# A change to a kernel

A Trainium2 kernel in raw Bass. Each change is traced through the code before it is run; then its result is given, and at the end why.

## The inputs

From the reference program:

~~~python
kernel_name = 'mk_audio_tower_d1_tok_audfeat768_r4_c40f69'
~~~

The reference program's inputs, by name, type and shape:

~~~text
x: float32 [64, 256, 192]
L0_tok_Wq: float32 [8, 16]
L0_tok_bq: float32 [8]
L0_tok_Wkv: float32 [16, 16]
L0_tok_bkv: float32 [8]
L0_attn_Wq: float32 [192, 768]
L0_attn_Wk: float32 [192, 192]
L0_attn_Wv: float32 [192, 192]
L0_attn_Wo: float32 [768, 192]
L0_ffn_in_weight: float32 [768, 192]
L0_ffn_in_bias: float32 [768]
L0_ffn_out_weight: float32 [768, 192]
~~~

## The kernel

This version passes the check below. Parts that the changes do not touch are left out, as marked.

~~~python
from contextlib import ExitStack
import numpy as np
import concourse.bass as bass
from concourse import mybir
ALU = mybir.AluOpType
ACT = mybir.ActivationFunctionType
F32 = mybir.dt.float32
F32R = mybir.dt.float32r
BF16 = mybir.dt.bfloat16
AX_X = mybir.AxisListType.X
P = 128
D = 192
D2 = D - P
DP = 2 * P
T = 16
T2 = T // 2
NH, NKV, HD = 12, 3, 64
REP = NH // NKV
DQ, DKV = NH * HD, NKV * HD
NW = DQ + 2 * P + DKV
V_COLS = slice(NW - DP, NW)
V_OF = DP - DKV
PROJ = (3, 0, 1, 2)
HID = 768
NM = HID // P
SCALE = float(np.float32((HD * 4 / 12) ** -0.5))
TOK_SCALE = float(np.float32(1.0) / np.sqrt(np.float32(D)))
EPS = 1e-5
HEADS = (0, 4, 1, 5, 2, 6, 3, 7, 8, 10, 9, 11)
SLOT = {h: h if h < 8 else (8, 9, 10, 11)[h - 8] for h in range(NH)}
SCORE_ORDER = (8, 4, 9, 5, 0, 6, 1, 7, 2, 10, 3, 11)
BANK_ENDS = (7, 3, 11)
GROUPS = (1, 0, 2)
B32 = 32
NB = P // B32
PIECES = ((0, 8), (8, 4))
NEG = -1e30
HEAD_ROWS = [16 * r + i + 32 * u for r in range(2) for u in range(2) for i in range(16)]
GELU_ORDER = (4, 5, 0, 1, 2, 3)
SWAP = [(i + 16) % 32 for i in range(32)]
# ... lines 41 to 46 left out
    blk = (token[:, None] // T2 == row[None, :] // T2)
    def lanes(low, high, factor):
        rows = (np.concatenate([low, high], 1)[token] * np.float32(factor)).astype(np.float32).T[HEAD_ROWS]
        return np.concatenate([rows, rows], 0)
# ... lines 51 to 57 left out
def program(nc, x, w_tok, b_tok, bq_row, w_att1, w_att2, wo, w_in1, w_in2, b_in, w_out,
            c_ident, c_rope_kc, c_rope_ks, c_rope_qc, c_rope_qs, c_mask, c_blk, out):
    NSEQ = x.shape[0]
    NP = NSEQ // 2
    with ExitStack() as ctx:
        def sb(name, shape, dt=F32):
            return ctx.enter_context(nc.sbuf_tensor(name, shape, dt))
        def sem(name):
            return ctx.enter_context(nc.semaphore(name))
        RING = [ctx.enter_context(nc.psum_tensor(f"ring{a}", [P, 1536], F32)) for a in range(2)]
        B6 = ctx.enter_context(nc.psum_tensor("bank6", [P, 512], F32))
        B7 = ctx.enter_context(nc.psum_tensor("bank7", [P, 512], F32))
        TOK_QK, TOK_REST = RING[1][:, 0:512], RING[1][:, 512:512 + DP]
        TOK_VQ = (B7[:, 0:2 * D], RING[1][:, 1024:1024 + 2 * D])
        TOK_S, TOK_AT, TOK_H = RING[1][:, 512 + DP:1024], B7[:, 0:DP], RING[0][:, 512:512 + 2 * D]
        HIDDEN = (RING[0][:, 1024:1536], B6[:], RING[1][:, 512:1024])
        ATT_Y, ATT_Y0 = RING[1][:, 1024:1024 + D], B6[:, 0:D]
        LAST_T, LAST_Y = (B7[:], RING[1][:, 0:512], B7[:]), B7[:, 0:D]
        FFN_Y, FFN_Y_END = B6[:, 0:2 * D], RING[0][:, 512:512 + 2 * D]
        FIRST_T = (B6[:], B7[:], RING[0][:, 1024:1536])
        V_MM = RING[0][:, 1024:1536].rearrange("p (a c) -> p a c", a=2)
        ident = sb("ident", [P, P])
        rope_kc, rope_ks, rope_qc, rope_qs = (sb(n, [P, P]) for n in ("rope_kc", "rope_ks", "rope_qc", "rope_qs"))
        smask, blk = sb("smask", [P, P]), sb("blk", [P, P // 2])
        half_neg, warm = sb("half_neg", [P, 2]), sb("warm", [P, 2])
        still = sb("still", [P, 2 * D])
        wrep = sb("wrep", [P, 3, T2])
        bd_qk, bd_vqv = sb("bd_qk", [P, P]), sb("bd_vqv", [P, 3, P // 2])
        bqk_row, bias_rows = sb("bqk_row", [P, DP]), sb("bias_rows", [P, 2])
        bias_sc = sb("bias_sc", [P, 1])
        w_raw1, w_raw2 = sb("w_raw1", [P, NW]), sb("w_raw2", [P, NW])
        WH1, WL1, W2S = (sb(n, [P, NW], F32R) for n in ("WH1", "WL1", "W2S"))
# ... lines 90 to 92 left out
        b_hid, wout_sb = sb("b_hid", [P, NM]), sb("wout_sb", [P, NM, D])
# ... lines 94 to 101 left out
        st1, mv1, ve1, rs1 = sb("st1", [P, 2, 6]), sb("mv1", [P, 2, 2]), sb("ve1", [P, 2]), sb("rs1", [P, 2])
        xn = sb("xn", [P, 2, DP])
        XH, XL = sb("XH", [P, 2, 2, P], F32R), sb("XL", [P, 2, 2, P], F32R)
        rot_c, rot_s, qkT = (sb(n, [P, 4, 2, 2, P]) for n in ("rot_c", "rot_s", "qkT"))
        m_neg, e_sum, e_rcp = (sb(n, [P, 2, NH]) for n in ("m_neg", "e_sum", "e_rcp"))
        E, EB, ET = (sb(n, [P, 2, NH * P]) for n in ("E", "EB", "ET"))
        v_tok, v_late, OT = sb("v_tok", [P, 2, DKV]), sb("v_late", [P, DKV]), sb("OT", [P, 2, DQ])
        h2, h2_kept = sb("h2", [P, 2, D]), sb("h2_kept", [P, 2, D])
        st2, mv2, ve2, rs2 = sb("st2", [P, 2, 6]), sb("mv2", [P, 2, 2]), sb("ve2", [P, 2]), sb("rs2", [P, 2])
        hn, off2 = sb("hn", [P, 2, DP]), sb("off2", [P, 1])
        HH, HL = sb("HH", [P, 2, 2, P], F32R), sb("HL", [P, 2, 2, P], F32R)
        G, out_sb = sb("G", [P, NM, 2 * P]), sb("out_sb", [P, 2, D])
        s_const, s_w1, s_w2, s_w3 = sem("s_const"), sem("s_w1"), sem("s_w2"), sem("s_w3")
        s_scaled, s_bd, s_hi, s_lo, s_zero, s_warm = (
            sem(n) for n in ("s_scaled", "s_bd", "s_hi", "s_lo", "s_zero", "s_warm"))
        s_warm_exp, s_padded, s_still, s_low = sem("s_warm_exp"), sem("s_padded"), sem("s_still"), sem("s_low")
        pool_passed, dve_passed = sem("pool_passed"), sem("dve_passed")
        x_loaded = sem("x_loaded")
        qkT_mm, s_mm, aT_mm, h_mm = (sem(n) for n in ("qkT_mm", "s_mm", "aT_mm", "h_mm"))
        vq_mm = sem("vq_mm")
        tqk_out, s_masked, s_max = (sem(n) for n in ("tqk_out", "s_masked", "s_max"))
        t_exp, t_rcp, t_norm = sem("t_exp"), sem("t_rcp"), sem("t_norm")
        aT_out, vq_out, h_out = sem("aT_out"), sem("vq_out"), sem("h_out")
        ln1_st, ln1_mv, ln1_ve, ln1_rs, xn_out = (
            sem(n) for n in ("ln1_st", "ln1_mv", "ln1_ve", "ln1_rs", "xn_out"))
# ... lines 127 to 139 left out
        y_mm, h2_out, h2_copied = sem("y_mm"), sem("h2_out"), sem("h2_copied")
# ... lines 141 to 145 left out
        gelu_out = sem("gelu_out")
        ffn_mm, res_out, stored = sem("ffn_mm"), sem("res_out"), sem("stored")
        x_dram = x.rearrange("s (i r) d -> s r i d", i=2)
        spill = nc.dram_tensor("spill", (2, P, NH * P), F32, kind="Internal").ap()
        block = ctx.enter_context(nc.Block())
        def need(eng, s, value):
            if not isinstance(value, int) or value > 0:
                eng.wait_ge(s, value)
        def wait_apart(eng, passed, *waits):
            for s, v in waits:
                need(eng, s, v)
            eng.sem_inc(passed, 1)
        def run(eng, step):
            step(-1, False, True, False, False)
            step(0, True, True, False, False)
            step(1, True, True, True, False)
            with eng.Fori(2, NP - 1) as p:
                step(p, True, True, True, True)
            step(NP - 1, True, False, True, True)
            step(NP, False, False, True, True)
            step(NP + 1, False, False, False, True)
        @block.sync
        def _(sp):
            def load(n):
                for a in range(2):
                    rows = x_dram[bass.ds(2 * n + a, 1)].rearrange("o r i d -> (o r) i d")
                    sp.dma_start(x_sb[:, :, a, :], rows).then_inc(x_loaded, 16)
                    sp.dma_start(x2_sb[:, :, a * D2:(a + 1) * D2], rows[:, :, P:D]).then_inc(x_loaded, 16)
            def blocks_moved(a, q):
                for k, (s0, heads) in enumerate(PIECES):
                    c = slice(s0 * P, (s0 + heads) * P)
                    sp.wait_ge(blocks_out, 6 * q + 3 * a + 2 + k)
                    need(sp, filled[k], 64 * (2 * (q - 1) + a + 1))
                    sp.dma_start(spill[a, :, c], EB[:, a, c]).then_inc(spilled[k], 16)
                for k, (s0, heads) in enumerate(PIECES):
                    c = slice(s0 * P, (s0 + heads) * P)
                    need(sp, pv_mm, 4 * (q - 1) + 2 * a + k + 1)
                    sp.wait_ge(spilled[k], 16 * (2 * q + a + 1))
                    for j in range(NB):
                        sp.dma_start(ET[j * B32:(j + 1) * B32, a, c].rearrange("r (i e) -> r i e", i=NB),
                                     spill[a, :, c].rearrange("(i r) (j e) -> j r i e", i=NB, j=NB)[j]
                                     ).then_inc(filled[k], 16)
            def load_ahead(n):
                sp.wait_ge(s_mm, n)
                load(n)
            def store(n):
                sp.wait_ge(res_out, n + 1)
                for k in range(2):
                    sp.dma_start(out[bass.ds(2 * n, 2), k * D2:(k + 1) * D2].rearrange("a r d -> r a d"),
                                 out_sb[(1 - k) * D2:(2 - k) * D2]).then_inc(stored, 16)
            def step(p, att, ffn, fin, more):
                if ffn and not (isinstance(p, int) and p == NP):
                    blocks_moved(1, p - 1)
                if more:
                    load_ahead(p + 2)
                if isinstance(p, int) and p == 0:
                    for k in range(2):
                        sp.sem_inc(spilled[k], 16)
                        sp.sem_inc(filled[k], 64)
                elif att:
                    blocks_moved(0, p)
                if fin:
                    store(p - 2)
            load(0)
            for dst, src in ((smask, c_mask), (ident, c_ident), (rope_kc, c_rope_kc), (rope_ks, c_rope_ks),
                             (rope_qc, c_rope_qc), (rope_qs, c_rope_qs)):
                sp.dma_start(dst[:], src).then_inc(s_const, 16)
            step(-1, False, False, False, True)
            step(0, True, False, False, True)
            step(1, True, True, False, True)
            with sp.Fori(2, NP - 2) as p:
                step(p, True, True, True, True)
            step(NP - 2, True, True, True, False)
            step(NP - 1, True, True, True, False)
            step(NP, False, True, True, False)
            step(NP + 1, False, False, True, False)
            sp.wait_ge(stored, 32 * NP)
        @block.scalar
        def _(act):
            for dst, src in ((wrep[:].rearrange("p j s -> p (j s)"), w_tok), (blk[:], c_blk), (bias_rows[:], b_tok),
                             (bqk_row[:, 0:P], bq_row)):
                act.dma_start(dst, src).then_inc(s_w1, 16)
            act.wait_ge(s_zero, 1)
            act.wait_ge(s_warm_exp, 1)
            nc.scalar.activation(warm[:, 1:2], half_neg[:, 0:1], ACT.Exp).then_inc(s_warm_exp, 1)
            act.wait_ge(x_loaded, 64)
            for dst, src in ((w_raw1, w_att1), (w_raw2, w_att2)):
                act.dma_start(dst[:], src).then_inc(s_w2, 16)
            for dst, src in ((win_raw[:, 0:HID], w_in1), (win_raw[:, HID:2 * HID], w_in2), (b_hid[:], b_in),
                             (wo_sb[:], wo.rearrange("(m r) d -> r m d", r=P)),
                             (wout_sb[:], w_out.rearrange("(m r) d -> r m d", r=P))):
                act.dma_start(dst, src).then_inc(s_w3, 16)
            def step(p, att, tok, ffn, fin):
                n = p + 1
                att_first = isinstance(p, int) and p == 0
                def score_exp(a, k):
                    g = GROUPS[k]
                    act.wait_ge(max_out, 6 * p + 3 * a + k + 1)
                    for s in range(REP * g, REP * (g + 1)):
                        last = nc.scalar.activation(E[:, a, s * P:(s + 1) * P], RING[a][:, s * P:(s + 1) * P], ACT.Exp,
                                                    bias=m_neg[:, a, s:s + 1], accum_out=e_sum[:, a, s:s + 1])
                    last.then_inc(exp_out, 1)
                def heads_out(q):
                    for b, c in enumerate((slice(0, 512), slice(512, DQ))):
                        heads = (c.stop - c.start) // P
                        act.wait_ge(pv_mm, 4 * q + b + 1)
                        nc.scalar.copy(OT[:, 0, c].rearrange("p (h i c) -> p h i c", h=heads, i=NB),
                                       RING[0][:, c].rearrange("p (i h c) -> p h i c", h=heads, i=NB)).then_inc(OT_out, 1)
                def tok_vq(i):
                    act.wait_ge(vq_mm, 2 * n + i + 1)
                    for k, (dst, bias) in enumerate(((t_v, bias_rows[:, 1:2]), (t_q, bias_sc[:]))):
                        r0 = (i ^ k) * (P // 2)
                        rows = slice(r0, r0 + P // 2)
                        nc.scalar.activation(dst[rows], TOK_VQ[i][rows].rearrange("p (a d) -> p a d", a=2),
                                             ACT.Identity, bias=bias[rows]).then_inc(vq_out, 1)
                def first_copied(k):
                    g = GROUPS[k]
                    s0, heads = PIECES[g // 2]
                    h0 = REP * g - s0
                    act.wait_ge(first_mm, k + 1)
                    nc.scalar.copy(
                        ET[:, 0, s0 * P:(s0 + heads) * P].rearrange("p (i h c) -> p h i c", i=NB, h=heads)[:, h0:h0 + REP],
                        FIRST_T[k].rearrange("p (h i c) -> p h i c", h=REP, i=NB)).then_inc(first_out, 1)
                if att and not att_first:
                    act.wait_ge(s_warm_exp, p + 1)
                    nc.scalar.activation(warm[:, 1:2], half_neg[:, 0:1], ACT.Exp).then_inc(s_warm_exp, 1)
                if ffn:
                    act.wait_ge(ln2_off, p)
                    need(act, hT_mm, p - 1)
                    nc.scalar.activation(hn[:, 0, 0:D], h2[:, 0, :], ACT.Identity, scale=rs2[:, 0:1], bias=off2[:])
                    nc.scalar.activation(hn[:, 0, D:DP], h2[:, 0, P:D], ACT.Identity, scale=rs2[:, 0:1],
                                         bias=off2[:]).then_inc(hn_out[0], 1)
                if att:
                    act.wait_ge(h_out, p + 1)
                    need(act, h2_out, 2 * p - 1)
                    nc.scalar.copy(h_cur[0][:], h_next[:, 0, :]).then_inc(h_kept[0], 1)
                    nc.scalar.copy(h_wait[:], h_next[:, 1, :]).then_inc(h_moved, 1)
                if tok:
                    if isinstance(p, int) and p == -1:
                        act.wait_ge(s_scaled, 4)
                    tok_vq(0)
                    tok_vq(1)
                    if isinstance(p, int) and p == -1:
                        act.wait_ge(s_w2, 16 * 2)
                        nc.scalar.copy(WH1[:], w_raw1[:]).then_inc(s_hi, 1)
                    act.wait_ge(s_max, n + 1)
                    for a in range(2):
                        nc.scalar.activation(t_e[:, a, :], t_s[:, a, :], ACT.Exp, bias=t_neg[:, a:a + 1],
# ... lines 294 to 300 left out
                if tok:
                    act.wait_ge(aT_mm, n + 1)
                    nc.scalar.copy(t_aT[:].rearrange("p a c -> p (a c)"), TOK_AT).then_inc(aT_out, 1)
                if att_first:
# ... lines 305 to 310 left out
                if att:
                    act.wait_ge(v_out, p + 1)
                    need(act, pv_mm, 4 * p)
                    nc.scalar.copy(v_late[:], v_tok[:, 1]).then_inc(v_kept, 1)
                    act.wait_ge(h_moved, p + 1)
                    need(act, h2_out, 2 * p)
                    nc.scalar.copy(h_cur[1][:], h_wait[:]).then_inc(h_kept[1], 1)
                if ffn:
                    act.wait_ge(hT_mm, p)
                    nc.scalar.copy(HH[:].rearrange("p c a t -> p (c a t)"), B7[:]).then_inc(HH_out, 1)
                if att_first:
# ... lines 322 to 328 left out
                if tok:
                    act.wait_ge(xT_mm, n + 1)
                    nc.scalar.copy(XH[:].rearrange("p c a t -> p (c a t)"), B7[:]).then_inc(XH_out, 1)
                    if isinstance(p, int) and p == -1:
                        act.wait_ge(s_w3, 16 * 5)
                        nc.scalar.copy(FH1[:], win_raw[:, 0:HID]).then_inc(s_hi, 1)
                        nc.scalar.copy(F2S[:], win_raw[:, HID:2 * HID]).then_inc(s_hi, 1)
                if att_first:
                    score_exp(1, 1)
                    score_exp(1, 2)
                if ffn:
                    act.wait_ge(s_warm, p)
                    nc.scalar.activation(warm[:, 0:1], warm[:, 0:1], ACT.Gelu).then_inc(s_warm, 1)
                    for m in GELU_ORDER if att else range(NM):
                        act.wait_ge(hid_mm, 3 * (p - 1) + m // 2 + 1)
                        nc.scalar.activation(G[:, m, :], HIDDEN[m // 2][:, (m % 2) * DP:(m % 2 + 1) * DP], ACT.Gelu,
                                             bias=b_hid[:, m:m + 1]).then_inc(gelu_out, 1)
            run(act, step)
        @block.gpsimd
        def _(pool):
            nc.gpsimd.memset(half_neg[:], -0.5).then_inc(s_zero, 1)
            nc.gpsimd.memset(warm[:, 0:1], 0.0).then_inc(s_warm, 1)
            nc.gpsimd.memset(warm[:, 1:2], 0.0).then_inc(s_warm_exp, 1)
            nc.gpsimd.memset(still[:], 0.0).then_inc(s_still, 1)
            def step(p, att, tok, ffn, fin):
                n = p + 1
                def rstd2(done, a):
                    wait_apart(pool, pool_passed, (ln2_mv, done))
                    nc.gpsimd.tensor_scalar(ve2[:, a:a + 1], mv2[:, a, 1:2], EPS, None, ALU.add).then_inc(ln2_ve, 1)
                    pool.wait_ge(ln2_ve, done)
                    nc.gpsimd.tensor_tensor(rs2[:, a:a + 1], ve2[:, a:a + 1], half_neg[:, 0:1],
                                            ALU.pow).then_inc(ln2_rs, 1)
                    if a == 0:
                        wait_apart(pool, pool_passed, (ln2_rs, done))
                        nc.gpsimd.tensor_scalar(off2[:], mv2[:, a, 0:1], rs2[:, a:a + 1], -1.0,
                                                ALU.mult, ALU.mult).then_inc(ln2_off, 1)
                def rotated(a, i, done):
                    b = PROJ[i]
                    pool.wait_ge(rot_out, 4 * p + i + 1)
                    sin = (rope_ks if b == 3 else rope_qs)[:].rearrange("p (o t) -> p o t", o=1).broadcast_to([P, 2, P])
                    nc.gpsimd.tensor_tensor(rot_s[:, b, :, a], rot_s[:, b, :, a], sin, ALU.mult).then_inc(sin_out, 1)
                    pool.wait_ge(sin_out, 8 * p + done)
                    nc.gpsimd.tensor_tensor(qkT[:, b, :, a], rot_c[:, b, :, a], rot_s[:, b, :, a],
                                            ALU.add).then_inc(q_out, 1)
                def probs(a, k, q):
                    g = GROUPS[k]
                    pool.wait_ge(rcp_out, 6 * q + 3 * a + k + 1)
                    e = E[:, a, 512 * g:512 * (g + 1)].rearrange("p (h k) -> p h k", h=REP)
                    r = e_rcp[:, a, REP * g:REP * (g + 1)].rearrange("p (h o) -> p h o", o=1).broadcast_to([P, REP, P])
                    nc.gpsimd.tensor_tensor(e, e, r, ALU.mult).then_inc(prob_out, 1)
                if ffn:
                    rstd2(2 * p - 1, 0)
                if att:
                    need(pool, sc_mm, 6 * p)
                    for i in range(4):
                        rotated(0, i, i + 1)
                    for i in range(4):
                        rotated(1, i, i + 5)
                if att and not (isinstance(p, int) and p == 0):
                    probs(0, 1, p)
                    probs(0, 2, p)
                if ffn:
                    rstd2(2 * p, 1)
                    wait_apart(pool, pool_passed, (h2_out, 2 * p), (res_out, p - 1))
                    nc.gpsimd.tensor_copy(h2_kept[:], h2[:]).then_inc(h2_copied, 1)
                if isinstance(p, int) and p == -1:
                    pool.wait_ge(s_hi, 2)
                    nc.gpsimd.tensor_tensor(W2S[D2:P, :], w_raw2[D2:P, :], W2S[D2:P, :].bitcast(F32),
                                            ALU.subtract).then_inc(s_low, 1)
                    pool.wait_ge(s_low, 1)
                if tok:
                    wait_apart(pool, pool_passed, (ln1_mv, 2 * n + 2))
                    nc.gpsimd.tensor_scalar(ve1[:], mv1[:, :, 1], EPS, None, ALU.add).then_inc(ln1_ve, 1)
                    pool.wait_ge(ln1_ve, n + 1)
                    nc.gpsimd.tensor_tensor(rs1[:], ve1[:], half_neg[:], ALU.pow).then_inc(ln1_rs, 1)
                if att:
                    for k in range(NKV):
                        probs(1, k, p)
                if isinstance(p, int) and p == -1:
                    pool.wait_ge(s_hi, 4)
                    nc.gpsimd.tensor_tensor(F2S[D2:P, :], win_raw[D2:P, HID:2 * HID], F2S[D2:P, :].bitcast(F32),
                                            ALU.subtract).then_inc(s_low, 1)
                    pool.wait_ge(s_low, 2)
            run(pool, step)
        @block.vector
        def _(dve):
            for a in range(2):
                nc.vector.memset(qT2[(1 - a) * D2:(2 - a) * D2, a, :], 0.0).then_inc(s_padded, 1)
            dve.wait_ge(s_w1, 16 * 4)
            nc.vector.tensor_scalar(wrep[:, 0, :], wrep[:, 0, :], TOK_SCALE, None, ALU.mult).then_inc(s_scaled, 1)
            nc.vector.tensor_scalar(bias_sc[:], bias_rows[:, 0:1], TOK_SCALE, None, ALU.mult).then_inc(s_scaled, 1)
            nc.vector.tensor_scalar(bqk_row[:, 0:P], bqk_row[:, 0:P], TOK_SCALE, None, ALU.mult).then_inc(s_scaled, 1)
            nc.vector.memset(bqk_row[:, P:DP], 0.0).then_inc(s_scaled, 1)
            dve.wait_ge(s_scaled, 4)
            blk_v = blk[:].rearrange("p (b s) -> p b s", s=T2)
            for j, dst in ((0, bd_qk[:, 0:P // 2]), (1, bd_qk[:, P // 2:P]),
                           (2, bd_vqv[:, 0]), (0, bd_vqv[:, 1]), (2, bd_vqv[:, 2])):
                nc.vector.tensor_tensor(dst.rearrange("p (b s) -> p b s", s=T2), blk_v,
                                        wrep[:, j:j + 1, :].broadcast_to([P, 8, T2]), ALU.mult).then_inc(s_bd, 1)
            def attention_lo():
                dve.wait_ge(s_hi, 1)
                nc.vector.tensor_tensor(WL1[:], w_raw1[:], WH1[:].bitcast(F32), ALU.subtract).then_inc(s_lo, 1)
            def ffn_lo():
                dve.wait_ge(s_hi, 3)
                nc.vector.tensor_tensor(FL1[:], win_raw[:, 0:HID], FH1[:].bitcast(F32), ALU.subtract).then_inc(s_lo, 1)
            def stats(src, st, mv, a, s_st, s_mv, done):
                nc.vector.bn_stats(st[:, a, :], src[:, a, :]).then_inc(s_st, 1)
                wait_apart(dve, dve_passed, (s_st, done))
                nc.vector.bn_aggr(mv[:, a, :], st[:, a, :]).then_inc(s_mv, 1)
            def normalise(src, mean_var, rs, dst, a):
                nc.vector.tensor_scalar(dst[:, a, 0:D], src[:, a, :], mean_var[:, a, 0:1], rs[:, a:a + 1],
                                        ALU.subtract, ALU.mult)
                return nc.vector.tensor_scalar(dst[:, a, D:DP], src[:, a, P:D], mean_var[:, a, 0:1], rs[:, a:a + 1],
                                               ALU.subtract, ALU.mult)
            def step(p, att, tok, ffn, fin):
                n = p + 1
                att_first = isinstance(p, int) and p == 0
                att_last = isinstance(p, int) and p == NP - 1
                def rotate(i):
                    b = PROJ[i]
                    if i == 0:
                        need(dve, q_out, 8 * p)
                    dve.wait_ge(qk_mm, 4 * p + i + 1)
                    src = RING[0][:, 512 * (i % 2):512 * (i % 2 + 1)]
                    cos = (rope_kc if b == 3 else rope_qc)[:].rearrange("p (o t) -> p o t", o=1).broadcast_to([P, 4, P])
                    nc.vector.tensor_tensor(rot_c[:, b].rearrange("p c a t -> p (c a) t"),
                                            src.rearrange("p (x t) -> p x t", t=P), cos, ALU.mult)
                    nc.vector.stream_shuffle(rot_s[:, b].rearrange("p c a t -> p (c a t)"), src, SWAP).then_inc(rot_out, 1)
                def v_out_of_psum():
                    need(dve, v_kept, p)
                    need(dve, pv_mm, 4 * (p - 1) + 2)
                    dve.wait_ge(v_mm, p + 1)
                    nc.vector.tensor_copy(v_tok[:], V_MM[:, :, V_OF:DP]).then_inc(v_out, 1)
                def key_max(a, which):
                    for k in which:
                        g = GROUPS[k]
                        dve.wait_ge(sc_mm, 6 * p + 3 * a + k + 1)
                        nc.vector.tensor_reduce(
                            m_neg[:, a, REP * g:REP * (g + 1)],
                            RING[a][:, 512 * g:512 * (g + 1)].rearrange("p (h k) -> p h k", k=P),
                            AX_X, ALU.max, negate=True).then_inc(max_out, 1)
                def blocks_turned(a, k, q):
                    g = GROUPS[k]
# ... lines 472 to 482 left out
                def sums_inverted(a, k, q):
                    g = GROUPS[k]
                    dve.wait_ge(exp_out, 6 * q + 3 * a + k + 1)
                    own = slice(REP * g, REP * (g + 1))
                    nc.vector.reciprocal(e_rcp[:, a, own], e_sum[:, a, own]).then_inc(rcp_out, 1)
                def normalised(k, q):
                    g = GROUPS[k]
                    dve.wait_ge(rcp_out, 6 * q + k + 1)
                    e = E[:, 0, 512 * g:512 * (g + 1)].rearrange("p (h k) -> p h k", h=REP)
                    r = e_rcp[:, 0, REP * g:REP * (g + 1)].rearrange("p (h o) -> p h o", o=1).broadcast_to([P, REP, P])
                    nc.vector.tensor_tensor(e, e, r, ALU.mult).then_inc(norm_out, 1)
                def last_copied(k):
                    g = GROUPS[k]
                    s0, heads = PIECES[g // 2]
                    h0 = REP * g - s0
                    dve.wait_ge(last_mm, k + 1)
                    nc.vector.tensor_copy(
                        ET[:, 1, s0 * P:(s0 + heads) * P].rearrange("p (i h c) -> p h i c", i=NB, h=heads)[:, h0:h0 + REP],
                        LAST_T[k].rearrange("p (h i c) -> p h i c", h=REP, i=NB)).then_inc(last_out, 1)
                def heads_out(q, ring=RING[1]):
                    for b, c in enumerate((slice(0, 512), slice(512, DQ))):
                        heads = (c.stop - c.start) // P
                        dve.wait_ge(pv_mm, 4 * q + 2 + b + 1)
                        nc.vector.tensor_copy(OT[:, 1, c].rearrange("p (h i c) -> p h i c", h=heads, i=NB),
                                              ring[:, c].rearrange("p (i h c) -> p h i c", h=heads, i=NB)
                                              ).then_inc(OT1_out, 1)
                def attention_added(a, done):
                    dve.wait_ge(y_mm, done)
                    if a == 0:
                        need(dve, hn_out[0], (done - 1) // 2 if isinstance(done, int) else p)
                    y = ATT_Y
                    if att_first and a == 0:
                        y = ATT_Y0
                    if a == 1 and not att:
                        y = LAST_Y
                    nc.vector.tensor_tensor(h2[:, a, :], y, h_cur[a][:], ALU.add).then_inc(h2_out, 1)
                def attention_stats(a, done):
                    dve.wait_ge(h2_out, done)
                    stats(h2, st2, mv2, a, ln2_st, ln2_mv, done)
                def ffn_result():
                    dve.wait_ge(ffn_mm, 2 * (p - 1))
                    need(dve, stored, 32 * (p - 2))
                    dve.wait_ge(h2_copied, p - 1)
                    y = FFN_Y_END if isinstance(p, int) and p == NP + 1 else FFN_Y
                    nc.vector.tensor_tensor(out_sb[:], y.rearrange("p (a d) -> p a d", a=2), h2_kept[:],
                                            ALU.add).then_inc(res_out, 1)
                def x_lo():
                    dve.wait_ge(XH_out, n + 1)
                    nc.vector.tensor_tensor(XL[:].rearrange("p c a t -> p (c a t)"), B7[:],
                                            XH[:].rearrange("p c a t -> p (c a t)").bitcast(F32),
                                            ALU.subtract).then_inc(XL_out, 1)
                def h_added():
                    dve.wait_ge(h_mm, n + 1)
                    need(dve, h_moved, n)
                    nc.vector.tensor_tensor(h_next[:], TOK_H.rearrange("p (a d) -> p a d", a=2), t_q[:],
                                            ALU.add).then_inc(h_out, 1)
                def h_stats():
                    dve.wait_ge(h_out, n + 1)
                    for a in range(2):
                        nc.vector.bn_stats(st1[:, a, :], h_next[:, a, :]).then_inc(ln1_st, 1)
                    wait_apart(dve, dve_passed, (ln1_st, 2 * n + 2))
                    for a in range(2):
                        nc.vector.bn_aggr(mv1[:, a, :], st1[:, a, :]).then_inc(ln1_mv, 1)
                def x_normalised():
                    dve.wait_ge(ln1_rs, n + 1)
                    need(dve, xT_mm, n)
                    for a in range(2):
                        normalise(h_next, mv1, rs1, xn, a).then_inc(xn_out, 1)
# ... lines 551 to 559 left out
                if tok:
                    dve.wait_ge(qkT_mm, n + 1)
                    if isinstance(p, int) and p == -1:
                        dve.wait_ge(s_bd, 5)
                    nc.vector.tensor_tensor(qkT1[:], TOK_QK.rearrange("p (a c) -> p a c", a=2),
                                            bqk_row[:].rearrange("p (o c) -> p o c", o=1).broadcast_to([P, 2, DP]), ALU.add)
                    for a in range(2):
                        own = slice(a * D2, (a + 1) * D2)
                        nc.vector.tensor_tensor(qT2[own, a, :], TOK_REST[own, 0:P], bqk_row[own, 0:P], ALU.add)
                    nc.vector.tensor_copy(kT2[:], TOK_REST[:, P:DP]).then_inc(tqk_out, 1)
                if att:
                    v_out_of_psum()
                if tok:
# ... lines 573 to 575 left out
                    nc.vector.tensor_tensor(t_s[:], TOK_S.rearrange("p (a c) -> p a c", a=2),
                                            smask[:].rearrange("p (o c) -> p o c", o=1).broadcast_to([P, 2, P]),
                                            ALU.add).then_inc(s_masked, 1)
                    dve.wait_ge(s_masked, n + 1)
                    nc.vector.tensor_reduce(t_neg[:], t_s[:], AX_X, ALU.max, negate=True).then_inc(s_max, 1)
                if att:
                    key_max(0, (0,))
                if tok:
# ... lines 584 to 587 left out
                    nc.vector.tensor_tensor(t_a[:], t_e[:], t_rs[:].rearrange("p (a o) -> p a o", o=1).broadcast_to([P, 2, P]),
                                            ALU.mult).then_inc(t_norm, 1)
                    if isinstance(p, int) and p == -1:
                        attention_lo()
# ... lines 592 to 621 left out
                if ffn:
                    dve.wait_ge(ln2_rs, 2 * p)
                    need(dve, hT_mm, p - 1)
                    normalise(h2, mv2, rs2, hn, 1).then_inc(hn_out[1], 1)
                if tok and not att_first:
                    h_added()
                if att:
                    key_max(1, (0,))
                if att_first:
                    x_normalised()
                if ffn:
                    dve.wait_ge(HH_out, p)
                    nc.vector.tensor_tensor(HL[:].rearrange("p c a t -> p (c a t)"), B7[:],
                                            HH[:].rearrange("p c a t -> p (c a t)").bitcast(F32),
                                            ALU.subtract).then_inc(HL_out, 1)
                if fin:
                    ffn_result()
                if att:
                    key_max(1, (1,))
                if tok and not att_first:
                    h_stats()
                if att:
                    key_max(1, (2,))
                    sums_inverted(1, 0, p)
                if tok and not att_first:
                    x_normalised()
                if att_first:
                    x_lo()
# ... lines 650 to 674 left out
        def _(pe):
            def group(out_ap, terms):
                for i, (lhsT, rhs) in enumerate(terms):
                    last = nc.tensor.matmul(out_ap, lhsT, rhs, start=(i == 0), stop=(i == len(terms) - 1))
                return last
            def step(p, att, tok, ffn, fin):
# ... lines 681 to 685 left out
                def qk_projected(i):
# ... lines 687 to 692 left out
                    for half in range(2):
                        c = slice((2 * b + half) * P, (2 * b + half + 1) * P)
                        for k, (w, r) in enumerate(((WH1, xh[0]), (WL1, xh[0]), (W2S, xh[1]), (WH1, xl[0]), (W2S, xl[1]))):
                            if i == 0 and half == 0 and k == 3:
                                pe.wait_ge(XL_out, p + 1)
                            last = nc.tensor.matmul(RING[0][:, 512 * (i % 2) + half * DP:512 * (i % 2) + (half + 1) * DP],
                                                    w[:, c], r, start=(k == 0), stop=(k == 4))
                    last.then_inc(qk_mm, 1)
                def v_projected():
                    if fin:
                        pe.wait_ge(gelu_out, 6 * (p - 2) + 4)
                    for a in range(2):
                        last = group(V_MM[:, a], [(t[:, k, a], w[:, V_COLS]) for t, k, w in
                                                  ((XH, 0, WH1), (XH, 0, WL1), (XH, 1, W2S), (XL, 0, WH1), (XL, 1, W2S))])
                    last.then_inc(v_mm, 1)
                def ffn_second(a, q, ms=range(NM)):
                    for m in ms:
                        if ends and q == NP - 1:
                            pe.wait_ge(gelu_out, 6 * q + m + 1)
                        elif m == 0:
                            pe.wait_ge(gelu_out, 6 * q + 6)
                        y = FFN_Y_END if ends and q == NP - 1 else FFN_Y
                        last = nc.tensor.matmul(y[:, a * D:(a + 1) * D], G[:, m, a * P:(a + 1) * P], wout_sb[:, m, :],
                                                start=(m == 0), stop=(m == NM - 1))
                    if NM - 1 in ms:
                        last.then_inc(ffn_mm, 1)
                def scores(a):
                    pe.wait_ge(q_out, 8 * p + 4 * a + 4)
                    if a == 0:
                        pe.wait_ge(v_out, p + 1)
                    elif tok:
                        pe.wait_ge(s_masked, n + 1)
                    for h in SCORE_ORDER:
                        if a == 1 and h == 8:
                            need(pe, h2_out, 2 * p)
                        t, half = divmod(HEADS.index(h), 2)
                        if h == 10:
# ... lines 730 to 767 left out
                def first_probs_turned(k):
                    g = GROUPS[k]
                    pe.wait_ge(norm_out, k + 1)
                    for h in range(REP):
                        c = slice((REP * g + h) * P, (REP * g + h + 1) * P)
                        last = nc.tensor.transpose(FIRST_T[k][:, h * P:(h + 1) * P], E[:, 0, c], ident[:])
                    last.then_inc(first_mm, 1)
                def last_probs_turned(k):
                    g = GROUPS[k]
                    pe.wait_ge(prob_out, 5 * p + 3 + k - 2)
                    if k == 2:
                        pe.wait_ge(last_out, 1)
                    for h in range(REP):
                        c = slice((REP * g + h) * P, (REP * g + h + 1) * P)
                        last = nc.tensor.transpose(LAST_T[k][:, h * P:(h + 1) * P], E[:, 1, c], ident[:])
                    last.then_inc(last_mm, 1)
                def kept_warm(count):
                    for _ in range(count):
                        nc.tensor.matmul(B6[:, 0:2 * D], still[:, 0:P], still[:], start=True, stop=True)
# ... lines 787 to 812 left out
                def tok_qk():
                    pe.wait_ge(x_loaded, 64 * (n + 1))
                    if ffn:
                        pe.wait_ge(exp_out, 6 * p)
                    if fin:
                        pe.wait_ge(gelu_out, 6 * (p - 2) + 2)
                    for i in range(2):
                        dst = TOK_REST.rearrange("p (b c) -> p b c", b=4)[:, qk_columns[i]]
                        nc.tensor.matmul(dst, x2_sb[:, i], bd_qk[:], start=True, stop=True)
                    for i in range(2):
                        for a in range(2):
                            dst = TOK_QK[:, a * DP:(a + 1) * DP].rearrange("p (b c) -> p b c", b=4)[:, qk_columns[i]]
                            last = nc.tensor.matmul(dst, x_sb[:, i, a, 0:P], bd_qk[:], start=True, stop=True)
                    last.then_inc(qkT_mm, 1)
                def tok_vq():
                    need(pe, h2_out, 2 * p - 1)
                    for i, bank in enumerate(TOK_VQ):
                        nc.tensor.matmul(bank, bd_vqv[:, i:i + 2].rearrange("p b c -> p (b c)"),
                                         x_sb[:, i].rearrange("p a d -> p (a d)"), start=True, stop=True).then_inc(vq_mm, 1)
                def tok_scores():
                    if isinstance(p, int) and p == -1:
                        pe.wait_ge(s_padded, 2)
                    pe.wait_ge(tqk_out, n + 1)
                    for a in range(2):
                        last = group(TOK_S[:, a * P:(a + 1) * P], (
                            (qkT1[:, a, 0:P], qkT1[:, a, P:DP]), (qT2[:, a], kT2[:])))
                    last.then_inc(s_mm, 1)
                def tok_probs_turned():
                    if first == "tok":
                        pe.wait_ge(s_const, 16 * 6)
                    pe.wait_ge(t_norm, n + 1)
                    for a in range(2):
                        last = nc.tensor.transpose(TOK_AT[:, a * P:(a + 1) * P], t_a[:, a, :], ident[:])
                    last.then_inc(aT_mm, 1)
                def tok_h():
                    if att:
                        pe.wait_ge(exp_out, 6 * p + 1)
                    pe.wait_ge(aT_out, n + 1)
                    for a in range(2):
                        last = nc.tensor.matmul(TOK_H[:, a * D:(a + 1) * D], t_aT[:, a, :], t_v[:, a, :],
                                                start=True, stop=True)
                    last.then_inc(h_mm, 1)
                def x_turned():
                    for a in range(2):
                        pe.wait_ge(xn_out, 2 * n + a + 1)
                        for c in range(2):
                            last = nc.tensor.transpose(B7[:, (2 * c + a) * P:(2 * c + a + 1) * P],
                                                       xn[:, a, c * P:(c + 1) * P], ident[:])
                    last.then_inc(xT_mm, 1)
                def hn_turned():
                    pe.wait_ge(hn_out[0], p)
                    pe.wait_ge(hn_out[1], p)
                    if tok:
                        pe.wait_ge(aT_out, n + 1)
                    else:
                        pe.wait_ge(XL_out, NP)
                    for c in range(2):
                        for a in range(2):
                            last = nc.tensor.transpose(B7[:, (2 * c + a) * P:(2 * c + a + 1) * P],
                                                       hn[:, a, c * P:(c + 1) * P], ident[:])
                    last.then_inc(hT_mm, 1)
                def output(a, q):
# ... lines 875 to 879 left out
                    elif last_pair:
                        pe.wait_ge(last_out, 3)
                    else:
                        pe.wait_ge(h2_out, 2 * q + 1)
                    y = ATT_Y0 if first == "att" else ATT_Y
                    if a == 1 and last_pair:
                        y = LAST_Y
                    for t in range(6):
                        if t % 4 == 0:
                            pe.wait_ge(OT_out if a == 0 else OT1_out, 2 * q + t // 4 + 1)
                        last = nc.tensor.matmul(y, OT[:, a, t * P:(t + 1) * P], wo_sb[:, t, :],
                                                start=(t == 0), stop=(t == 5))
                    last.then_inc(y_mm, 1)
                if first == "tok":
                    pe.wait_ge(s_still, 1)
                    kept_warm(2)
                    pe.wait_ge(s_bd, 5)
                if first == "att":
                    pe.wait_ge(s_lo, 1)
                    pe.wait_ge(s_low, 1)
                if att:
                    qk_projected(0)
                    qk_projected(1)
                if tok:
                    tok_qk()
                if att:
                    qk_projected(2)
                    qk_projected(3)
                if tok:
# ... lines 909 to 961 left out
def laid_out(x, tok_Wq, tok_bq, tok_Wkv, tok_bkv, Wq, Wk, Wv, Wo, in_weight, in_bias, out_weight):
# ... lines 963 to 967 left out
    return {
        "x": x,
        "w_tok": np.tile(np.concatenate([tok_Wq.T, tok_Wkv.T], axis=1), (P // T, 1)),
        "b_tok": np.tile(np.stack([tok_bq, tok_bkv], axis=1), (P // T2, 1)),
        "bq_row": np.tile(tok_bq[None, :], (P, P // T2)),
# ... lines 973 to 978 left out
_INS = ["x", "L0_tok_Wq", "L0_tok_bq", "L0_tok_Wkv", "L0_tok_bkv", "L0_attn_Wq", "L0_attn_Wk", "L0_attn_Wv",
        "L0_attn_Wo", "L0_ffn_in_weight", "L0_ffn_in_bias", "L0_ffn_out_weight"]
def kernel(**inputs):
# ... lines 982 to 988 left out
    for name, a in list(given.items()) + list(const_tables().items()):
        a = _np.ascontiguousarray(a)
        arrays[f"in_{name}_dram"] = a
        args.append(nc.dram_tensor(f"in_{name}_dram", a.shape, _mybir.dt.from_np(a.dtype), kind="ExternalInput").ap())
    out = nc.dram_tensor("out_dram", (64, 128, 192), _mybir.dt.float32, kind="ExternalOutput").ap()
# ... lines 994 to 997 left out
~~~

## The check

Each version is built for the chip and then run in the instruction-level simulator with its race detector on. The run must end, and the outputs must be finite and agree with the reference within bounds. A version can fail by a data race, a semaphore race, a deadlock, NaN or inf, wrong values, a read of memory that it has not written, or a refusal by the build. The simulator fills memory that was never written with NaN and refuses most reads of bytes that still belong to an earlier tile. The race detector takes semaphore waits and drains, with what follows from them, as order. Queue order serves between TensorE's matmuls and transposes, except in the row-tile case below; on another engine it does not order a compute instruction's write after an earlier compute instruction's read, whatever the distance. It also counts as data races, when nothing orders them, two engines on one PSUM bank and 32-partition quadrant, reads included; two matmuls from different row tiles of one tiling mode into one bank and quadrant; and two Pool instructions in which different Q7 cores both read or both write the same 16 partitions, the cores being counted from each operand's start partition. A wait on an engine's compute instruction covers its earlier compute instructions. Most reads of SBUF or PSUM bytes last written under another tensor's name are refused, padding included.

## Change 1, to the kernel above

~~~diff
--- before.py
+++ after.py
@@ -111,6 +111,7 @@
         hn, off2 = sb("hn", [P, 2, DP]), sb("off2", [P, 1])
         HH, HL = sb("HH", [P, 2, 2, P], F32R), sb("HL", [P, 2, 2, P], F32R)
         G, out_sb = sb("G", [P, NM, 2 * P]), sb("out_sb", [P, 2, D])
+        s_w0, s_res, s_last, s_last_act = sem("s_w0"), sem("s_res"), sem("s_last"), sem("s_last_act")
         s_const, s_w1, s_w2, s_w3 = sem("s_const"), sem("s_w1"), sem("s_w2"), sem("s_w3")
         s_scaled, s_bd, s_hi, s_lo, s_zero, s_warm = (
             sem(n) for n in ("s_scaled", "s_bd", "s_hi", "s_lo", "s_zero", "s_warm"))
@@ -188,6 +189,11 @@
             def load_ahead(n):
                 sp.wait_ge(s_mm, n)
                 load(n)
+            def store_last(k):
+                for a in range(2):
+                    sp.wait_ge(s_res, a + 1)
+                    sp.dma_start(out[2 * NP - 2 + a, k * D2:(k + 1) * D2],
+                                 out_sb[(1 - k) * D2:(2 - k) * D2, a]).then_inc(s_last, 16)
             def store(n):
                 sp.wait_ge(res_out, n + 1)
                 for k in range(2):
@@ -206,6 +212,8 @@
                     blocks_moved(0, p)
                 if fin:
                     store(p - 2)
+            for dst, src in ((wrep[:].rearrange("p j s -> p (j s)"), w_tok), (blk[:], c_blk)):
+                sp.dma_start(dst, src).then_inc(s_w0, 16)
             load(0)
             for dst, src in ((smask, c_mask), (ident, c_ident), (rope_kc, c_rope_kc), (rope_ks, c_rope_ks),
                              (rope_qc, c_rope_qc), (rope_qs, c_rope_qs)):
@@ -218,12 +226,13 @@
             step(NP - 2, True, True, True, False)
             step(NP - 1, True, True, True, False)
             step(NP, False, True, True, False)
-            step(NP + 1, False, False, True, False)
-            sp.wait_ge(stored, 32 * NP)
+            store_last(0)
+            sp.wait_ge(stored, 32 * (NP - 1))
+            sp.wait_ge(s_last, 16 * 2)
+            sp.wait_ge(s_last_act, 16 * 2)
         @block.scalar
         def _(act):
-            for dst, src in ((wrep[:].rearrange("p j s -> p (j s)"), w_tok), (blk[:], c_blk), (bias_rows[:], b_tok),
-                             (bqk_row[:, 0:P], bq_row)):
+            for dst, src in ((bqk_row[:, 0:P], bq_row), (bias_rows[:], b_tok)):
                 act.dma_start(dst, src).then_inc(s_w1, 16)
             act.wait_ge(s_zero, 1)
             act.wait_ge(s_warm_exp, 1)
@@ -344,6 +353,9 @@
                         nc.scalar.activation(G[:, m, :], HIDDEN[m // 2][:, (m % 2) * DP:(m % 2 + 1) * DP], ACT.Gelu,
                                              bias=b_hid[:, m:m + 1]).then_inc(gelu_out, 1)
             run(act, step)
+            for a in range(2):
+                act.wait_ge(s_res, a + 1)
+                act.dma_start(out[2 * NP - 2 + a, D2:2 * D2], out_sb[0:D2, a]).then_inc(s_last_act, 16)
         @block.gpsimd
         def _(pool):
             nc.gpsimd.memset(half_neg[:], -0.5).then_inc(s_zero, 1)
@@ -414,17 +426,19 @@
         def _(dve):
             for a in range(2):
                 nc.vector.memset(qT2[(1 - a) * D2:(2 - a) * D2, a, :], 0.0).then_inc(s_padded, 1)
-            dve.wait_ge(s_w1, 16 * 4)
+            dve.wait_ge(s_w0, 16 * 2)
             nc.vector.tensor_scalar(wrep[:, 0, :], wrep[:, 0, :], TOK_SCALE, None, ALU.mult).then_inc(s_scaled, 1)
-            nc.vector.tensor_scalar(bias_sc[:], bias_rows[:, 0:1], TOK_SCALE, None, ALU.mult).then_inc(s_scaled, 1)
-            nc.vector.tensor_scalar(bqk_row[:, 0:P], bqk_row[:, 0:P], TOK_SCALE, None, ALU.mult).then_inc(s_scaled, 1)
-            nc.vector.memset(bqk_row[:, P:DP], 0.0).then_inc(s_scaled, 1)
-            dve.wait_ge(s_scaled, 4)
+            dve.wait_ge(s_scaled, 1)
             blk_v = blk[:].rearrange("p (b s) -> p b s", s=T2)
             for j, dst in ((0, bd_qk[:, 0:P // 2]), (1, bd_qk[:, P // 2:P]),
                            (2, bd_vqv[:, 0]), (0, bd_vqv[:, 1]), (2, bd_vqv[:, 2])):
                 nc.vector.tensor_tensor(dst.rearrange("p (b s) -> p b s", s=T2), blk_v,
                                         wrep[:, j:j + 1, :].broadcast_to([P, 8, T2]), ALU.mult).then_inc(s_bd, 1)
+            dve.wait_ge(s_w1, 16 * 2)
+            nc.vector.tensor_scalar(bias_sc[:], bias_rows[:, 0:1], TOK_SCALE, None, ALU.mult).then_inc(s_scaled, 1)
+            nc.vector.tensor_scalar(bqk_row[:, 0:P], bqk_row[:, 0:P], TOK_SCALE, None, ALU.mult).then_inc(s_scaled, 1)
+            nc.vector.memset(bqk_row[:, P:DP], 0.0).then_inc(s_scaled, 1)
+            dve.wait_ge(s_scaled, 4)
             def attention_lo():
                 dve.wait_ge(s_hi, 1)
                 nc.vector.tensor_tensor(WL1[:], w_raw1[:], WH1[:].bitcast(F32), ALU.subtract).then_inc(s_lo, 1)
@@ -519,12 +533,17 @@
                 def attention_stats(a, done):
                     dve.wait_ge(h2_out, done)
                     stats(h2, st2, mv2, a, ln2_st, ln2_mv, done)
+                def last_result(a):
+                    dve.wait_ge(ffn_mm, 2 * NP - 1 + a)
+                    need(dve, stored, 32 * (NP - 1))
+                    dve.wait_ge(h2_copied, NP)
+                    nc.vector.tensor_tensor(out_sb[:, a], FFN_Y_END[:, a * D:(a + 1) * D], h2_kept[:, a],
+                                            ALU.add).then_inc(s_res, 1)
                 def ffn_result():
                     dve.wait_ge(ffn_mm, 2 * (p - 1))
                     need(dve, stored, 32 * (p - 2))
                     dve.wait_ge(h2_copied, p - 1)
-                    y = FFN_Y_END if isinstance(p, int) and p == NP + 1 else FFN_Y
-                    nc.vector.tensor_tensor(out_sb[:], y.rearrange("p (a d) -> p a d", a=2), h2_kept[:],
+                    nc.vector.tensor_tensor(out_sb[:], FFN_Y.rearrange("p (a d) -> p a d", a=2), h2_kept[:],
                                             ALU.add).then_inc(res_out, 1)
                 def x_lo():
                     dve.wait_ge(XH_out, n + 1)
@@ -634,7 +653,10 @@
                     nc.vector.tensor_tensor(HL[:].rearrange("p c a t -> p (c a t)"), B7[:],
                                             HH[:].rearrange("p c a t -> p (c a t)").bitcast(F32),
                                             ALU.subtract).then_inc(HL_out, 1)
-                if fin:
+                if isinstance(p, int) and p == NP + 1:
+                    last_result(0)
+                    last_result(1)
+                elif fin:
                     ffn_result()
                 if att:
                     key_max(1, (1,))
@@ -826,6 +848,8 @@
                     last.then_inc(qkT_mm, 1)
                 def tok_vq():
                     need(pe, h2_out, 2 * p - 1)
+                    if first == "tok":
+                        pe.wait_ge(s_bd, 5)
                     for i, bank in enumerate(TOK_VQ):
                         nc.tensor.matmul(bank, bd_vqv[:, i:i + 2].rearrange("p b c -> p (b c)"),
                                          x_sb[:, i].rearrange("p a d -> p (a d)"), start=True, stop=True).then_inc(vq_mm, 1)
@@ -893,7 +917,7 @@
                 if first == "tok":
                     pe.wait_ge(s_still, 1)
                     kept_warm(2)
-                    pe.wait_ge(s_bd, 5)
+                    pe.wait_ge(s_bd, 2)
                 if first == "att":
                     pe.wait_ge(s_lo, 1)
                     pe.wait_ge(s_low, 1)
~~~

### Trace

1. The hunks in order.
   - Four new semaphores: `s_w0`, `s_res`, `s_last`, `s_last_act`.
   - SP gets `store_last(k)`, which stores half `k` of the last pair, per sequence, behind `s_res`.
   - SP now loads `wrep` and `blk` first, on `s_w0`.
   - SP's `step(NP + 1, ...)` becomes `store_last(0)` with three final waits.
   - Activation's preamble loads only `bqk_row` and `bias_rows` on `s_w1`.
   - Activation stores rows `D2:2*D2` of the last pair after `run`.
   - Vector builds `bd_qk` and `bd_vqv` first, then scales the biases.
   - Vector gets `last_result(a)`; `ffn_result` loses its `FFN_Y_END` branch; step `NP + 1` calls `last_result(0)` and `last_result(1)`.
   - PE's first `s_bd` wait drops to 2, and `tok_vq` gains `s_bd` 5.

2. Is every constant loaded before its reader? Vector waits `s_w0` 32, the full count of two DMAs, then scales `wrep[:, 0, :]` and waits `s_scaled` 1 before reading it. The two biases are read after `s_w1` 32, again two DMAs. `bqk_row[:, P:DP]` is memset afterwards and lies outside the DMA's columns 0:128. `s_scaled` still totals 1 + 3 = 4, so Activation's `wait_ge(s_scaled, 4)` before `tok_vq(0)` covers `bias_sc`. It also follows Vector's `s_w1` wait, so `bias_rows` is covered too.

3. Is `s_bd` 2 enough for the first matmuls? The tuple's first two destinations are `bd_qk[:, 0:64]` and `bd_qk[:, 64:128]`; together they are all that `tok_qk` reads. `tok_vq` reads `bd_vqv[:, i:i+2]`, three slices written by increments 3 to 5, and it waits for 5. All five increments come from Vector in its order. Vector's own `s_bd` 5 wait stays. This part is ordered.

4. Do the last stores cover the output? With x of 64 sequences NP = 32, so `2 * NP - 2 + a` is 62 and 63. SP writes rows 0:64 from partitions 64:128, and Activation writes rows 64:128 from partitions 0:64, matching the old `(1 - k) * D2` mapping. Each waits `s_res` a + 1, and `s_res` comes only from Vector in order. `s_last` and `s_last_act` are waited at their full 32. `stored` reaches 32 · 31 = 992 from `store(0)` to `store(30)`, and `wait_ge(stored, 32 * (NP - 1))` asks for 992. No wait is stranded.

5. Is `out_sb` safe to overwrite at the end? `last_result` waits `stored` 992, so the stores of pair 30 have read it. `last_result(1)` writes `out_sb[:, 1]`, while the DMAs behind `s_res` 1 read `out_sb[:, 0]`. These are disjoint columns. `h2_kept` is covered by `h2_copied` 32, the same value that the old `p - 1` gave at p = 33.

6. Which PSUM bytes does `last_result(0)` read, and when? `FFN_Y_END` is `RING[0][:, 512:512 + 2 * D]`, columns 512 to 895. A bank holds 512 fp32 columns, so all of it is in bank 1 of `RING[0]`. Half a = 0 is columns 512:704 and half a = 1 is 704:896, in the same bank on all 128 partitions, four quadrants.
   The old code waited `ffn_mm` 2 · 32 = 64, both groups finished. The new code waits `2 * NP - 1 + a`: 63 for a = 0 and 64 for a = 1.

7. Can PE still be writing that bank at `ffn_mm` 63? `ffn_second` ends with `if NM - 1 in ms: last.then_inc(ffn_mm, 1)`, one increment per half, 64 in total. The matmul that carries increment 64 is the m = 5 matmul of the other half, and its output is `y[:, a * D:(a + 1) * D]` with `y = FFN_Y_END` for q = NP - 1. It is issued after the one carrying 63.
   The calls of `ffn_second` in the last step are in left-out lines. Whatever their order, the matmul of increment 64 comes after increment 63 and targets the bank Vector starts reading at 63.

8. Does anything else order the two? For this pair `ffn_second` waits only on `gelu_out`, which Activation supplies; Activation's gelus do not wait for Vector's read of `FFN_Y_END`. The read increments only `s_res`. That name is new, so no left-out, unchanged PE line can wait on it, and its printed waiters are SP and Activation after `run`. In the other direction, Vector's three waits are `ffn_mm` 63, `stored` 992 and `h2_copied` 32, and none of them follows from the last matmul. So the PE write of columns in 704:896 and the Vector read of 512:704 are unordered.

9. Do disjoint columns excuse it? The Trainium skill's PSUM page says that TensorE writing and VectorE reading one bank × quadrant at once raises a collision even at disjoint columns, with reads mostly returning wrong data; its rule is to guard by bank, not by address. The stated check counts two engines on one bank and quadrant as a data race, reads included.

10. Could an earlier failure come first? The preamble checks closed in steps 2 and 3, the stores and semaphores in steps 4 and 5. The new operands are legal: one PSUM input and one SBUF input, SBUF output, all fp32. No deadlock appears, since PE waits on nothing new from the tail. The one fault is the bank conflict in the final step, present on every schedule because the wait itself admits it. Forecast: the race detector reports `last_result(0)` against the last half's matmuls in bank 1 of `RING[0]`.

Verdict before the run: it fails with a data race (chance of passing: 4 in 100).

### Result

The version failed with a data race.

~~~text
PsumBankConflict: PSUM bank conflict (core 0): DVE READ(ring0) and the earlier PE WRITE(ring0) both use PSUM bank 1, partitions 0-31, and nothing orders them: the earlier instruction is PE instruction #5153 and engine DVE is only synchronized with PE instructions through #5147.
Prior Instruction I-2579 :  PE Matmult wait:S[gelu_out]>=192 out=[dt.float32@ring0_set+704:[[1536, 128], [1, 192]]] in=[dt.float32@wout_sb_set+960:[[1152, 128], [1, 192]], dt.float32@G_set+1408:[[1536, 128], [1, 128]]] start_tensor_calc=False stop_tensor_calc=True tile_size=(128, 128) tile_position=(0, 0)  update:S[ffn_mm]++1
Current Instruction I-1638 : DVE TensorTensor wait:S[h2_copied]>=32 out=[dt.float32@out_sb_set:[[384, 128], [1, 192]]] in=[dt.float32@ring0_set+512:[[1536, 128], [1, 192]], dt.float32@h2_kept_set:[[384, 128], [1, 192]]] op=AluOpType.add  update:S[s_res]++1
~~~

## Trying a fix

Steps 6 to 8 found it: the DVE TensorTensor reads `ring0` from 512 after `ffn_mm` 63, PE instruction #5147; the Matmult at +704, #5153, makes 64. Raising `last_result`'s wait guards the bank and keeps both adds and their split stores.

~~~diff
--- before.py
+++ after.py
@@ -535,5 +535,5 @@
                     stats(h2, st2, mv2, a, ln2_st, ln2_mv, done)
                 def last_result(a):
-                    dve.wait_ge(ffn_mm, 2 * NP - 1 + a)
+                    dve.wait_ge(ffn_mm, 2 * NP)
                     need(dve, stored, 32 * (NP - 1))
                     dve.wait_ge(h2_copied, NP)
~~~

Both adds now wait for `ffn_mm` 64, the last of two increments in each of 32 pairs, so every PE write to bank 1 precedes either read. The count is reachable: the old code waited for it too, and PE's last matmuls wait on no tail semaphore. The `s_res` counts and stores stay as they were. The remaining risk is a fault hidden behind the first, in the final stores, though their counts and rows check out. Chance of passing: 95 in 100.

The patched version passed the check.

The pass confirms that waiting for `ffn_mm` 64 removes the conflict and that no second fault was hidden behind it in the simulator; the patched version was not run on a chip. The patch cures the fault with the order that one shared bank requires. It gives up the overlap of the first add with the second half's matmuls, while the two adds and their per-sequence stores remain. No other printed place shows the same slip.

## Why change 1 failed

The rule is in the stated check and the Trainium skill's PSUM page: two engines whose accesses to one bank and quadrant are not ordered conflict even at disjoint columns. Before the change, `ffn_result` waited for both halves' increments before it read either, and that protected the same layout.

A chip would be harmed if the accesses overlap: the page measures an error status and mostly wrong data for colliding reads. This kernel on a chip: not run.

The trace in hindsight. The forecast was right. Steps 6 to 9 decided it: the wait value, the one bank for both halves, an increment still to come, and no excuse from disjoint columns. Step 7 left the call order of `ffn_second` to left-out lines, yet its argument held for either order; the message shows half 1 last. The patched version's pass supports the closings in steps 2 to 5 in the simulator: the split loads, `s_bd` 2, the store coverage and the waits. It does not test the change's earlier read, which the patch gave up. The trace named no second fault.

To carry over. When a wait is split so that one engine reads part of a PSUM result early, check which bank and quadrants the remaining matmuls write; without an order between them, disjoint columns of one bank and quadrant still conflict.
